# A change to a kernel

A Trainium2 kernel in Tile. Each change is traced through the code before it is run; then its result is given, and at the end why.

## The inputs

The reference program's inputs, by name, type and shape:

~~~text
x: float32 [2, 1024, 256]
ctx_1024: float32 [2, 77, 256]
L0_attn_Wq: float32 [256, 1024]
L0_attn_Wk: float32 [256, 1024]
L0_attn_Wv: float32 [256, 1024]
L0_attn_Wo: float32 [1024, 256]
L0_attn_W_feat: float32 [64, 128]
L0_xattn_Wq: float32 [256, 256]
L0_xattn_Wk: float32 [256, 256]
L0_xattn_Wv: float32 [256, 256]
L0_xattn_lambda_q1: float32 [8]
L0_xattn_lambda_q2: float32 [8]
L0_xattn_lambda_k1: float32 [8]
L0_xattn_lambda_k2: float32 [8]
L0_ffn_gate_w: float32 [16, 256]
L0_ffn_e_bias: float32 [16]
L0_ffn_gate_proj: float32 [16, 128, 256]
L0_ffn_up_proj: float32 [16, 128, 256]
L0_ffn_down_proj: float32 [16, 256, 128]
L0_ffn_shared_gate_w: float32 [128, 256]
L0_ffn_shared_up_w: float32 [128, 256]
L0_ffn_shared_down_w: float32 [256, 128]
~~~

## The kernel

This version passes the check below. Parts that the changes do not touch are left out, as marked.

~~~python
import math
from contextlib import ExitStack
import concourse.bass as bass
import concourse.tile as tile
from concourse import mybir
from concourse.bass import ts
from concourse.masks import make_identity
from concourse._compat import with_exitstack
FP = mybir.dt.float32
FR = mybir.dt.float32r
BF = mybir.dt.bfloat16
HP = mybir.dt.float16
I32 = mybir.dt.int32
U32 = mybir.dt.uint32
AF = mybir.ActivationFunctionType
ALU = mybir.AluOpType
AX = mybir.AxisListType
P = 128
B, T, D = 2, 1024, 256
BLK = 512
NBLK = B * T // BLK
BPB = T // BLK
NT = BLK // P
KC = D // P
H, HD, NF = 16, 64, 128
NPAIR = H // 2
QP = 2
EPS_DEN = 1e-6
NCTX = 77
XH, XHALF, XDH = 16, 8, 16
LAMBDA_INIT = 0.8
NSTK, SR, SH = 8, 32, 4
VCH = -(-XH // 2 * NCTX // P)
VLAST = XH // 2 * NCTX - (VCH - 1) * P
XU = 2
VHD = 3
NE, INTER = 16, 128
TOP_K = 4
GROUPS = ((0, 3), (3, 4))
TMAX = max((b - a) * NT for a, b in GROUPS)
NG, EPG = 4, 4
TOPK_GROUP, SCALING = 2, 2.5
LN_EPS = 1e-5
NTAB = SH + VCH * VHD + P + 2 * TMAX
FMAX = 3.4028234663852886e38
def bc(ap, shape):
    return ap.to_broadcast(shape)
def halves(h):
    return slice(h * HD, (h + 1) * HD), slice((1 - h) * HD, (2 - h) * HD)
@with_exitstack
def decoder_layer(
    ctx: ExitStack,
    tc: tile.TileContext,
    x, xT, ctxT,
    a_wq, a_wk, a_wv, a_wo, a_wf,
    x_wqT, x_wkT, x_wvT, lq1, lq2, lk1, lk2,
# ... lines 57 to 59 left out
):
    nc = tc.nc
    PSUM = bass.MemoryType.PSUM
    const = ctx.enter_context(tc.tile_pool(name="const", bufs=1))
    psum = ctx.enter_context(tc.tile_pool(name="psum", bufs=2, space=PSUM))
    BANKS = {"pj": 2, "nm": 2, "x": 4}
    PS = {
        "pj": "pv ppq ppk pfqp pfkpT pat pk pxg py",
        "nm": "pn pS pyT po pgu",
        "x": "s pkx pvx pt pq pd pxo pl pgs pso pc ptok",
    }
    PS = {n: tag for tag, names in PS.items() for n in names.split()}
    def ps(shape, name):
        tag = PS[name]
        return psum.tile(shape, FP, tag=tag, name=name, bufs=BANKS[tag])
    xs = [const.tile([P, NT, D], FP, name=f"xs{i}") for i in range(NBLK)]
    ident = const.tile([P, P], FP, name="ident")
    make_identity(nc, ident)
    causal = const.tile([P, P], FP, name="causal")
    nc.gpsimd.memset(causal, 1.0)
    nc.gpsimd.affine_select(
        out=causal, in_=causal, pattern=[[1, P]], compare_op=ALU.is_ge,
        fill=0.0, base=0, channel_multiplier=-1,
    )
    lnf = const.tile([P, 1], FP, name="lnf")
    nc.gpsimd.memset(lnf, -0.5 * math.log(NF))
    mhalf = const.tile([P, NT], FP, name="mhalf")
    nc.gpsimd.memset(mhalf, -0.5)
    before = const.tile([P, NE, NE], FP, name="before")
# ... lines 89 to 93 left out
    tab = const.tile([P, NTAB], FP, name="tab")
    nc.sync.dma_start(out=tab, in_=tables)
    own = tab[:, 0:SH]
    vown = tab[:, SH : SH + VCH * VHD].rearrange("p (c h) -> p c h", h=VHD)
    at = SH + VCH * VHD
    col, thr = tab[:, at : at + P], tab[:, at + P : at + P + TMAX]
    tokf = tab[:, at + P + TMAX :]
    tok = const.tile([P, TMAX], HP, name="tok")
    nc.vector.tensor_copy(tok, tokf)
    ones = const.tile([P, P], BF, name="ones")
    nc.gpsimd.memset(ones, 1.0)
    tri = const.tile([P, P], BF, name="tri")
# ... lines 106 to 110 left out
    bias = const.tile([P, NE], FP, name="bias")
    lam4 = const.tile([P, 4, XHALF], FP, name="lam4")
# ... lines 113 to 115 left out
    def split(hi, lo, src):
        nc.vector.tensor_copy(hi, src)
        nc.gpsimd.tensor_tensor(lo, src, hi.bitcast(FP), ALU.subtract)
    def mm3(out, terms):
        passes = []
        for (lh, ll), (rh, rl) in terms:
            passes += [(lh, rh), (lh, rl), (ll, rh)]
        for n, (l, r) in enumerate(passes):
            nc.tensor.matmul(
                out, l, r, start=(n == 0), stop=(n == len(passes) - 1)
            )
    def layernorm(xb, n, who):
        mv = stats.tile([P, n, 2], FP, tag=f"mv{who}", name="mv")
        for t in range(n):
            st = stats.tile([P, 6], FP, tag=f"st{who}", name="st")
            nc.vector.bn_stats(st, xb[:, t, :])
            nc.vector.bn_aggr(mv[:, t, :], st)
        ve = stats.tile([P, n], FP, tag=f"ve{who}", name="ve")
        nc.vector.tensor_scalar(ve, mv[:, :, 1], LN_EPS, None, ALU.add)
        rstd = stats.tile([P, n], FP, tag=f"rstd{who}", name="rstd")
        nc.gpsimd.tensor_tensor(rstd, ve, mhalf[:, 0:n], ALU.pow)
        shift = stats.tile([P, n], FP, tag=f"shift{who}", name="shift")
        nc.vector.scalar_tensor_tensor(
            shift, mv[:, :, 0], -1.0, rstd, ALU.mult, ALU.mult
        )
        for t in range(n):
            nc.scalar.activation(
                xb[:, t, :], xb[:, t, :], AF.Identity,
                scale=rstd[:, t : t + 1], bias=shift[:, t : t + 1],
            )
    stats = ctx.enter_context(tc.tile_pool(name="st", bufs=2))
    w2 = ctx.enter_context(tc.tile_pool(name="w2", bufs=1))
    pb = ctx.enter_context(tc.tile_pool(name="pb", bufs=2))
    dram = ctx.enter_context(
        tc.tile_pool(name="dram", bufs=1, space=bass.MemoryType.DRAM)
    )
    p1 = ExitStack()
    w1 = p1.enter_context(tc.tile_pool(name="w1", bufs=1))
    pa = p1.enter_context(tc.tile_pool(name="pa", bufs=2))
    ph = p1.enter_context(tc.tile_pool(name="ph", bufs=3))
    wf_raw = w1.tile([P, NF], FP, name="wf_raw")
    nc.sync.dma_start(out=wf_raw[0:HD, :], in_=a_wf)
    nc.sync.dma_start(out=wf_raw[HD:P, :], in_=a_wf)
    wf = []
    for h in range(2):
        mine, other = halves(h)
        w = w1.tile([P, NF], FP, name=f"wf{h}")
        nc.vector.tensor_copy(w[mine, :], wf_raw[mine, :])
        nc.gpsimd.memset(w[other, :], -0.5)
        wf.append(w)
    def load_xT(i):
        h = pa.tile([P, KC, BLK], FR, tag="xTh", name=f"xTh{i}", bufs=1)
        l = pa.tile([P, KC, BLK], FR, tag="xTl", name=f"xTl{i}", bufs=1)
        for kc in range(KC):
            raw = pa.tile([P, BLK], FP, tag="raw", name=f"xraw{i}", bufs=2)
            nc.sync.dma_start(out=raw, in_=xT[ts(kc, P), ts(i, BLK)])
            split(h[:, kc, :], l[:, kc, :], raw)
        return h, l
    def load_x(i):
        nc.sync.dma_start(
            out=xs[i], in_=x[ts(i, BLK), :].rearrange("(t p) d -> p t d", p=P)
        )
    def load_w(src, rows, cols, shape, tag, name, bufs):
        raw = pa.tile(shape, FP, tag="raw", name=f"{name}r", bufs=2)
        nc.sync.dma_start(
            out=raw, in_=src[rows, cols].rearrange("(c p) n -> p c n", p=P)
        )
        h = pa.tile(shape, FR, tag=f"{tag}h", name=f"{name}h", bufs=bufs)
        l = pa.tile(shape, FR, tag=f"{tag}l", name=f"{name}l", bufs=bufs)
        split(h, l, raw)
        return h, l
    def values(xTb, wvh):
        vx = pa.tile([P, NT, 2 * QP, HD + 1], FP, tag="vx", name="vx")
        nc.gpsimd.memset(vx[:, :, :, HD : HD + 1], 1.0)
        for c2 in range(NT // 2):
            pv = ps([P, 2, 2 * QP * HD], "pv")
            for cc in range(2):
                c = 2 * c2 + cc
                mm3(pv[:, cc, :], [
                    ((xTb[0][:, kc, ts(c, P)], xTb[1][:, kc, ts(c, P)]),
                     (wvh[0][:, kc, :], wvh[1][:, kc, :])) for kc in range(KC)
                ])
            nc.scalar.copy(
                vx[:, ts(c2, 2), :, 0:HD], pv.rearrange("p c (h d) -> p c h d", d=HD)
            )
        return vx
    def stacks(xTb, w, nm):
        pp = ps([P, BLK], f"pp{nm}")
        mm3(pp, [((w[0][:, kc, :], w[1][:, kc, :]),
                  (xTb[0][:, kc, :], xTb[1][:, kc, :])) for kc in range(KC)])
        out = []
        for h in range(2):
            mine, other = halves(h)
            s = pa.tile([P, BLK], FP, tag="st", name=f"{nm}s{h}", bufs=6)
            nc.scalar.copy(s[mine, :], pp[mine, :])
            nc.scalar.activation(s[other, :], pp[mine, :], AF.Square)
            out.append(s)
        return out
    def feature(s, h, nm):
        pf = ps([P, BLK], f"pf{nm}")
        nc.tensor.matmul(pf, wf[h], s, start=True, stop=True)
        f = ph.tile([P, BLK], FP, tag=nm, name=nm, bufs=4 if nm == "qp" else 2)
        nc.scalar.activation(f, pf, AF.Exp, bias=lnf)
        return f
    def inside(qp, kpT, last):
        pat = ps([P, NT, P], "pat")
        for c in range(NT):
            nc.tensor.matmul(
                pat[:, c, :], kpT[:, ts(c, P)], qp[:, ts(c, P)], start=True, stop=True
            )
        at = ph.tile([P, NT, P], FP, tag="at", name="at", bufs=2)
        nc.vector.scalar_tensor_tensor(
            at, pat, FMAX, bc(causal.unsqueeze(1), [P, NT, P]), ALU.min, ALU.mult
        )
        n = NT - 1 if last else NT
        pk = ps([P, NT, NF], "pk")
        for c in range(n):
            nc.tensor.transpose(pk[:, c, :], kpT[:, ts(c, P)], ident)
        kp = ph.tile([P, NT, NF], FP, tag="kp", name="kp", bufs=2)
        nc.scalar.copy(kp[:, 0:n, :], pk[:, 0:n, :])
        return at, kp
    state = [None] * NPAIR
    def outputs(pr, first, last, qps, ats, kps, vx, yTh, yTl):
        hp = pr % QP
        y = pa.tile([P, NT, 2 * HD], FP, tag="y", name="y", bufs=1)
        for c2 in range(NT // 2):
            pn = ps([P, 2, 2, HD + 1], "pn")
            for cc in range(2):
                c = 2 * c2 + cc
                S = None if first and c == 0 else state[pr]
                if not (last and c == NT - 1):
                    pS = ps([P, 2, HD + 1], "pS")
                    for h in range(2):
                        nc.tensor.matmul(
                            pS[:, h, :], kps[h][:, c, :], vx[:, c, 2 * hp + h, :],
                            start=True, stop=True,
                        )
                    kept = {"tag": f"S{pr}", "bufs": 1} if c == NT - 1 else {"tag": "S"}
                    Sn = pa.tile([P, 2, HD + 1], FP, name=f"S{pr}", **kept)
                    if S is None:
                        nc.vector.tensor_copy(Sn, pS)
                    else:
                        nc.vector.tensor_tensor(Sn, pS, S, ALU.add)
                    state[pr] = Sn
                for h in range(2):
                    nc.tensor.matmul(
                        pn[:, cc, h, :], ats[h][:, c, :], vx[:, c, 2 * hp + h, :],
                        start=True, stop=(S is None),
                    )
                    if S is not None:
                        nc.tensor.matmul(
                            pn[:, cc, h, :], qps[h][:, ts(c, P)], S[:, h, :],
                            start=False, stop=True,
                        )
            den = stats.tile([P, 2, 2], FP, tag="den", name="den")
            nc.vector.tensor_scalar(den, pn[:, :, :, HD], EPS_DEN, None, ALU.add)
            rec = stats.tile([P, 2, 2], FP, tag="rec", name="rec")
            nc.vector.reciprocal(rec, den)
            nc.vector.tensor_tensor(
                y[:, ts(c2, 2), :].rearrange("p c (h d) -> p c h d", h=2),
                pn[:, :, :, 0:HD],
                bc(rec.unsqueeze(3), [P, 2, 2, HD]),
                ALU.mult,
            )
        return y
    def turned(pr, y, yTh, yTl):
        hp = pr % QP
        pyT = ps([P, NT, P], "pyT")
        for c in range(NT):
            nc.tensor.transpose(pyT[:, c, :], y[:, c, :], ident)
        pyT = pyT.rearrange("p c t -> p (c t)")
        nc.scalar.copy(yTh[:, hp, :], pyT)
        nc.vector.tensor_tensor(
            yTl[:, hp, :], pyT, yTh[:, hp, :].bitcast(FP), ALU.subtract
        )
    def projected(i, qt, yTh, yTl):
        woh = load_w(a_wo, ts(qt, QP * P), ALL, [P, QP, D], "wo", f"wo{qt}", 1)
        for t2 in range(NT // 2):
            po = ps([P, 2, D], "po")
            for tt in range(2):
                t = 2 * t2 + tt
                mm3(po[:, tt, :], [
                    ((yTh[:, hp, ts(t, P)], yTl[:, hp, ts(t, P)]),
                     (woh[0][:, hp, :], woh[1][:, hp, :]))
                    for hp in range(QP)
                ])
            nc.vector.tensor_tensor(
                xs[i][:, ts(t2, 2), :], po, xs[i][:, ts(t2, 2), :], ALU.add
            )
        if qt == NPAIR // QP - 1:
            layernorm(xs[i], NT, "a")
    ALL = slice(0, D)
    def attention():
        made = {}
        def first_part(i, pr):
            if pr == 0:
                made["x"] = load_xT(i)
                load_x(i)
            wqk = [
                load_w(w, ALL, ts(pr, P), [P, KC, P], f"w{nm}", f"w{nm}{pr}", 2)
                for w, nm in ((a_wq, "q"), (a_wk, "k"))
            ]
            made["stacks"] = [
                stacks(made["x"], w, nm) for w, nm in zip(wqk, ("q", "k"))
            ]
            if pr % QP == 0:
                qt = pr // QP
                wvh = load_w(
                    a_wv, ALL, ts(qt, QP * P), [P, KC, QP * P], "wv", f"wv{qt}", 1
                )
                made["vx"] = values(made["x"], wvh)
        order = [(i, pr) for i in range(NBLK) for pr in range(NPAIR)]
        first_part(*order[0])
        behind = None
        for n, (i, pr) in enumerate(order):
            first = i % BPB == 0
            last = i % BPB == BPB - 1
            (qst, kst), vx = made["stacks"], made["vx"]
            feats = [
                (feature(qst[h], h, "qp"), feature(kst[h], h, "kpT")) for h in range(2)
            ]
            if behind is not None:
                turned(*behind[1])
                if behind[0] is not None:
                    projected(*behind[0])
            ats, kps = zip(*[inside(*feats[h], last) for h in range(2)])
            if n + 1 < len(order):
                first_part(*order[n + 1])
            if pr % QP == 0:
                yTh = pa.tile([P, QP, BLK], FR, tag="yTh", name="yTh", bufs=1)
                yTl = pa.tile([P, QP, BLK], FR, tag="yTl", name="yTl", bufs=1)
            y = outputs(
                pr, first, last, [f[0] for f in feats], ats, kps, vx, yTh, yTl
            )
            done = (i, pr // QP, yTh, yTl) if pr % QP == QP - 1 else None
            behind = (done, (pr, y, yTh, yTl))
            yield i
        turned(*behind[1])
        projected(*behind[0])
    def load2(src, n, name):
        t = w2.tile([P, KC, n], FP, name=name)
        nc.sync.dma_start(out=t, in_=src.rearrange("(kc p) n -> p kc n", p=P))
        return t
    def cross_weights():
        xwq = w2.tile([P, KC, D], FP, name="xwq")
        nc.sync.dma_start(out=xwq, in_=x_wqT.rearrange("(kc p) n -> p kc n", p=P))
        lprod = w2.tile([P, 2, XHALF], FP, name="lprod")
        nc.vector.tensor_tensor(lprod, lam4[:, 0:2, :], lam4[:, 2:4, :], ALU.mult)
        lsum = w2.tile([P, 2], FP, name="lsum")
        nc.vector.tensor_reduce(lsum, lprod, AX.X, ALU.add)
        lexp = w2.tile([P, 2], FP, name="lexp")
        nc.scalar.activation(lexp, lsum, AF.Exp)
        nlam = w2.tile([P, 1], FP, name="nlam")
        nc.vector.tensor_scalar(
            nlam, lexp[:, 1:2], lexp[:, 0:1], LAMBDA_INIT, ALU.subtract, ALU.subtract
        )
        return xwq, nlam
    def context(b):
        cT = pb.tile([P, KC, NCTX], FP, tag="cT", name="cT", bufs=1)
        nc.sync.dma_start(out=cT, in_=ctxT[b].rearrange("(kc p) n -> p kc n", p=P))
        xwk = pb.tile([P, KC, D], FP, tag="e", name="xwk")
        nc.sync.dma_start(out=xwk, in_=x_wkT.rearrange("(kc p) n -> p kc n", p=P))
        kq = pb.tile([P, 2, 2, NCTX], FP, tag="t2", name="kq")
# ... lines 379 to 387 left out
        kdr = dram.tile([2, 2, P, NCTX], FP, name=f"kdr{b}")
# ... lines 389 to 392 left out
        kst = pb.tile([P, NSTK, NCTX], FP, tag="e", name="kst")
# ... lines 394 to 398 left out
        kd = w2.tile([P, NSTK, SH, NCTX], FR, tag="kd", name=f"kd{b}")
# ... lines 400 to 404 left out
        xwv = pb.tile([P, KC, D], FP, tag="e", name="xwv")
        nc.sync.dma_start(out=xwv, in_=x_wvT.rearrange("(kc p) n -> p kc n", p=P))
        pv = ps([NCTX, D], "pvx")
        for kc in range(KC):
# ... lines 409 to 411 left out
        vc = pb.tile([NCTX, D], FP, tag="t2", name="vc")
        nc.scalar.copy(vc, pv)
        vdr = dram.tile([2, XH // 2 * NCTX, XDH], FP, name=f"vdr{b}")
# ... lines 415 to 419 left out
        vf = pb.tile([P, 2, VCH, XDH], FP, tag="vf", name="vf", bufs=1)
# ... lines 421 to 429 left out
        vbd = w2.tile([P, 2, VCH, VHD, XDH], FP, tag="vbd", name=f"vbd{b}")
# ... lines 431 to 440 left out
    def transposed(xb, nm):
        xT_ = pb.tile([P, KC, XU * P], FP, tag="xa", name=nm)
        pt = ps([P, KC, XU, P], "pt")
        for kc in range(KC):
            for t in range(XU):
                nc.tensor.transpose(pt[:, kc, t, :], xb[:, t, ts(kc, P)], ident)
        nc.scalar.copy(xT_, pt.rearrange("p k t n -> p k (t n)"))
        return xT_
    def mm(out, terms):
        for n, (l, r) in enumerate(terms):
            nc.tensor.matmul(out, l, r, start=(n == 0), stop=(n == len(terms) - 1))
    SCALE = 1.0 / math.sqrt(XHALF)
    def cross_queries(i, u, xwq):
        x1 = transposed(xs[i][:, ts(u, XU), :], "x1")
        n = XU * P
        qx = pb.tile([P, 2, 2, n], FP, tag="e", name="qx")
# ... lines 457 to 461 left out
        qdr = dram.tile([2, 2, P, n], FP, name=f"qdr{i}{u}")
# ... lines 463 to 466 left out
        qst = pb.tile([P, NSTK, n], FR, tag="qst", name="qst", bufs=2)
# ... lines 468 to 473 left out
    def cross_weigh(qst, g, kd, nlam):
        e = pb.tile([P, XH, NCTX], FP, tag="e", name="e")
        mx = stats.tile([P, XH], FP, tag="mx", name="mx")
        for m in range(NSTK // 2):
            s = ps([P, SH, NCTX], "s")
            nc.tensor.matmul(
                s, qst[:, g * NSTK // 2 + m, :], kd[:, g * NSTK // 2 + m],
                start=True, stop=True,
            )
            hs = ts(m, SH)
            nc.vector.tensor_reduce(mx[:, hs], s, AX.X, ALU.max)
            nc.vector.tensor_tensor(
                e[:, hs, :], s, bc(mx[:, hs].unsqueeze(2), [P, SH, NCTX]), ALU.subtract
            )
        nc.scalar.activation(e, e, AF.Exp, scale=SCALE)
        den = stats.tile([P, XH], FP, tag="xden", name="xden")
        nc.vector.tensor_reduce(den, e, AX.X, ALU.add)
        r = stats.tile([P, XH], FP, tag="xr", name="xr", bufs=3)
        nc.vector.reciprocal(r, den)
        r2 = r.rearrange("p (h s) -> p h s", s=2)
        c = stats.tile([P, XH // 2], FP, tag="xc", name="xc")
        nc.vector.scalar_tensor_tensor(
            c, r2[:, :, 1], nlam, den.rearrange("p (h s) -> p h s", s=2)[:, :, 0],
            ALU.mult, ALU.mult,
        )
        e2 = e.rearrange("p (h s) n -> p h s n", s=2)
        d = pb.tile([P, XH // 2, NCTX], FP, tag="d", name="d")
        n = XH // 4
        for h in range(n):
            nc.vector.scalar_tensor_tensor(
                d[:, h, :], e2[:, h, 1, :], c[:, h : h + 1], e2[:, h, 0, :],
                ALU.mult, ALU.add,
            )
        nc.gpsimd.tensor_tensor(
            d[:, n:], e2[:, n:, 1, :], bc(c[:, n:].unsqueeze(2), [P, XH // 2 - n, NCTX]),
            ALU.mult,
        )
        nc.gpsimd.tensor_tensor(d[:, n:], d[:, n:], e2[:, n:, 0, :], ALU.add)
        return d.rearrange("p h n -> p (h n)"), r2[:, :, 0]
    def cross_out(i, t, g, d, r, vbd):
        parts = []
        for c0, c1 in ((0, 4), (4, VCH)):
            pd = ps([P, 4, P], "pd")
            dT = pb.tile([P, 4, P], FP, tag="t2", name="dT")
            rows = P if c1 < VCH else VLAST
            for c in range(c0, c1):
                nc.tensor.transpose(
                    pd[0:rows, c - c0, :], d[:, c * P : c * P + rows], ident
                )
            nc.scalar.copy(dT[0:rows, 0 : c1 - c0, :], pd[0:rows, 0 : c1 - c0, :])
            parts += [(c, rows, dT[0:rows, c - c0, :]) for c in range(c0, c1)]
        po = ps([P, XH // 2 * XDH], "pxo")
        for c, rows, dTc in parts:
            h0 = c * P // NCTX
            nh = (c * P + rows - 1) // NCTX - h0 + 1
            nc.tensor.matmul(
                po[:, h0 * XDH : (h0 + nh) * XDH], dTc,
                vbd[0:rows, g, c, 0:nh, :].rearrange("p h d -> p (h d)"),
                start=(c == 0), stop=(c == VCH - 1), skip_group_check=True,
            )
        o = stats.tile([P, XH // 2, XDH], FP, tag="xo", name="xo")
        nc.vector.tensor_tensor(
            o, po.rearrange("p (h d) -> p h d", d=XDH),
            bc(r.unsqueeze(2), [P, XH // 2, XDH]), ALU.mult,
        )
        xb = xs[i][:, t, ts(g, XH // 2 * XDH)]
        nc.vector.tensor_tensor(xb, o.rearrange("p h d -> p (h d)"), xb, ALU.add)
    def moe_weights(pool):
        gw = pool.tile([P, KC, NE], FP, name="gw")
        nc.sync.dma_start(out=gw, in_=gate_wT.rearrange("(kc p) n -> p kc n", p=P))
        sh = pool.tile([P, 3, D], FP, name="sh")
        for kc in range(KC):
            nc.sync.dma_start(out=sh[:, kc, 0:INTER], in_=sgT[ts(kc, P), :])
            nc.sync.dma_start(out=sh[:, kc, INTER:D], in_=suT[ts(kc, P), :])
        nc.sync.dma_start(out=sh[:, KC, :], in_=sdT)
        return gw, sh
    def rank(val, n, tag):
        other = bc(val.unsqueeze(2), [P, XU, n, n])
        mine = bc(val.unsqueeze(3), [P, XU, n, n])
        eq = pb.tile([P, XU, n, n], FP, tag="t2", name="eq")
        gt = pb.tile([P, XU, n, n], FP, tag="t2", name="gt")
        nc.vector.tensor_tensor(eq, other, mine, ALU.is_equal)
        nc.vector.tensor_tensor(
            eq, eq, bc(before[:, 0:n, 0:n].unsqueeze(1), [P, XU, n, n]), ALU.mult
        )
        nc.vector.tensor_tensor(gt, other, mine, ALU.is_gt)
        nc.vector.tensor_tensor(gt, gt, eq, ALU.add)
        rk = stats.tile([P, XU, n], FP, tag=tag, name=tag)
        nc.vector.tensor_reduce(rk, gt, AX.X, ALU.add)
        return rk
    def route(i, u, gw, shared, batch):
        xb = xs[i][:, ts(u, XU), :]
        at = (i - batch["block"]) * NT + u * XU
        made = {}
        def logits():
            layernorm(xb, XU, "x")
            nc.sync.dma_start(
                out=batch["x2"][ts(at // XU, XU * P), :].rearrange("(t p) d -> p t d", p=P),
                in_=xb,
            )
            x2 = transposed(xb, "x2")
            pl = ps([P, XU, NE], "pl")
            for t in range(XU):
                mm(pl[:, t, :], [(x2[:, kc, ts(t, P)], gw[:, kc, :]) for kc in range(KC)])
            made["x2"], made["pl"] = x2, pl
        def ranks():
            pl = made["pl"]
            sc = stats.tile([P, XU, NE], FP, tag="sc", name="sc")
            nc.scalar.activation(sc, pl, AF.Exp, scale=-1.0)
            nc.vector.tensor_scalar(sc, sc, 1.0, None, ALU.add)
            nc.vector.reciprocal(sc, sc)
            v = stats.tile([P, XU, NE], FP, tag="v", name="v")
            nc.vector.tensor_tensor(v, sc, bc(bias.unsqueeze(1), [P, XU, NE]), ALU.add)
            NTG = XU * NG
            vp = v.rearrange("p t (g a b) -> p (t g) a b", g=NG, b=2)
            mm = stats.tile([P, NTG, 2, 2], FP, tag="mm", name="mm")
            nc.vector.tensor_tensor(mm[:, :, 0, :], vp[:, :, :, 0], vp[:, :, :, 1], ALU.max)
            nc.vector.tensor_tensor(mm[:, :, 1, :], vp[:, :, :, 0], vp[:, :, :, 1], ALU.min)
            tops = stats.tile([P, 3, NTG], FP, tag="tops", name="tops")
# ... lines 593 to 596 left out
            gs = stats.tile([P, XU, NG], FP, tag="gs", name="gs")
# ... lines 598 to 601 left out
            gmask = stats.tile([P, XU, NG], FP, tag="gmask", name="gmask")
            nc.vector.tensor_scalar(gmask, grk, float(TOPK_GROUP), None, ALU.is_lt)
            tmp = stats.tile([P, XU, NE], FP, tag="tmp", name="tmp")
# ... lines 605 to 614 left out
            ws = stats.tile([P, XU], FP, tag="ws", name="ws")
            nc.vector.tensor_reduce(ws, w, AX.X, ALU.add)
            nc.vector.tensor_scalar(ws, ws, 1e-20, None, ALU.add)
            wr = stats.tile([P, XU], FP, tag="wr", name="wr")
# ... lines 619 to 622 left out
            nc.vector.tensor_scalar(
                batch["sel"][:, tsl, :], erk, float(TOP_K), None, ALU.is_lt
            )
        def shared_expert():
            x2 = made["x2"]
            n = XU * P
            pg = ps([P, 2, n], "pgs")
            for g in range(2):
                mm(pg[:, g, :], [(shared[:, kc, ts(g, P)], x2[:, kc, :])
                                 for kc in range(KC)])
            hid = gated(pg[:, 0, :], pg[:, 1, :], pb, "s", [P, n])
            po = ps([P, XU, D], "pso")
            for t in range(XU):
                mm(po[:, t, :], [(hid[:, ts(t, P)], shared[:, KC, :])])
            nc.vector.scalar_tensor_tensor(xb, po, 0.5, xb, ALU.mult, ALU.add)
        return [logits, shared_expert, ranks]
    def gated(g, u, pool, tag, shape, bufs=1):
        th = pool.tile(shape, FP, tag=f"{tag}th", name=f"{tag}th", bufs=bufs)
        nc.scalar.activation(th, g, AF.Tanh, scale=0.5)
        nc.vector.scalar_tensor_tensor(th, th, 1.0, g, ALU.add, ALU.mult)
        nc.vector.tensor_tensor(th, th, u, ALU.mult)
        return th
    def new_group(b):
        n = (GROUPS[b][1] - GROUPS[b][0]) * NT
        slots = n * TOP_K + NE
        return {
            "block": GROUPS[b][0], "n": n, "slots": slots,
            "x2": dram.tile([n * P, D], FP, name=f"x2d{b}"),
            "y": dram.tile([slots * P, D], FP, name=f"yd{b}"),
            "w": pb.tile([P, n, NE], FP, tag=f"bw{b}", name="bw", bufs=1),
            "rank": pb.tile([P, n, NE], FP, tag=f"brank{b}", name="brank", bufs=1),
            "sel": pb.tile([P, n, NE], BF, tag=f"bsel{b}", name="bsel", bufs=1),
        }
    def dispatch(batch):
        sel, erk = batch["sel"], batch["rank"]
        n, slots = batch["n"], batch["slots"]
        pc = ps([P, n + 1, NE], "pc")
        nc.tensor.matmul(
            pc[:, 0:n, :], tri, sel, start=True, stop=False, skip_group_check=True
# ... lines 662 to 672 left out
        cmp = pb.tile([P, NE, n], FP, tag="t2", name="dcmp")
# ... lines 674 to 677 left out
        nt = stats.tile([P, NE], FP, tag="nt", name="nt")
        nc.vector.tensor_reduce(nt, cmp, AX.X, ALU.add)
        bf = pb.tile([P, NE, NE], FP, tag="t2", name="dbf")
# ... lines 681 to 683 left out
        t0 = stats.tile([P, NE], FP, tag="t0", name="t0")
        nc.vector.tensor_reduce(t0, bf, AX.X, ALU.add)
        t1 = stats.tile([P, NE], FP, tag="t1", name="t1")
        nc.vector.tensor_tensor(t1, t0, nt, ALU.add)
        ec = pb.tile([1, slots, NE], FP, tag="e", name="dec")
# ... lines 689 to 692 left out
        ef = stats.tile([1, slots], FP, tag="ef", name="ef")
        nc.vector.tensor_reduce(ef, ec, AX.X, ALU.add)
        ei = pb.tile([1, slots], I32, tag="ei", name="ei")
# ... lines 696 to 699 left out
        pos = pb.tile([P, n, NE], FP, tag="dpos", name="dpos", bufs=1)
# ... lines 701 to 704 left out
        oh = pb.tile([P, n, NE], FP, tag="doh", name="doh", bufs=1)
        pw = pb.tile([P, n, NE], FP, tag="dpw", name="dpw", bufs=1)
        slot = pb.tile([P, TOP_K, n], FP, tag="dslot", name="dslot", bufs=1)
        wk = pb.tile([P, TOP_K, n], FP, tag="dwk", name="dwk")
# ... lines 709 to 714 left out
        si = pb.tile([P, TOP_K, n], I32, tag="dsi", name="dsi")
        nc.vector.tensor_copy(si, slot)
        batch["slot"] = si
        sd = pb.tile([P, TOP_K, n], I32, tag="dsd", name="dsd", bufs=1)
        nc.vector.tensor_scalar(sd, si, 7, None, ALU.arith_shift_right)
        sf = pb.tile([P, TOP_K, n], FP, tag="dsf", name="dsf", bufs=1)
        nc.vector.tensor_copy(sf, sd)
        sj = pb.tile([P, TOP_K, n], FP, tag="dsj", name="dsj", bufs=1)
# ... lines 723 to 726 left out
        for k in range(TOP_K):
            for t0_ in range(0, n, NT):
                tt = slice(t0_, t0_ + NT)
                oj = pb.tile([P, NT, P], HP, tag="doj", name="doj")
                nc.vector.tensor_tensor(
                    oj, bc(col.unsqueeze(1), [P, NT, P]),
                    bc(sj[:, k, tt].unsqueeze(2), [P, NT, P]), ALU.is_equal,
                )
                om = pb.tile([P, NT, slots], HP, tag="dom", name="dom")
                nc.vector.tensor_tensor(
                    om, bc(col[:, 0:slots].unsqueeze(1), [P, NT, slots]),
                    bc(sf[:, k, tt].unsqueeze(2), [P, NT, slots]), ALU.is_equal,
                )
                nc.gpsimd.tensor_tensor(
                    om, om, bc(tok[:, tt].unsqueeze(2), [P, NT, slots]), ALU.mult
                )
                for t in range(NT):
                    nc.tensor.matmul(
                        pt, oj[:, t, :], om[:, t, :],
                        start=(k + t0_ + t == 0),
                        stop=(k == TOP_K - 1 and t0_ + t == n - 1),
                    )
        ti = pb.tile([P, slots], I32, tag="dti", name="dti")
        nc.vector.tensor_copy(ti, pt)
        batch["token"] = ti
    def combine(batch):
        for t in range(batch["n"]):
            i, ti = batch["block"] + t // NT, t % NT
            xb = xs[i][:, ti : ti + 1, :]
            for k in range(TOP_K):
                yk = pe.tile([P, D], FP, tag="yk", name="yk", bufs=8)
                nc.gpsimd.indirect_dma_start(
                    out=yk, out_offset=None, in_=batch["y"],
                    in_offset=bass.IndirectOffsetOnAxis(
                        ap=batch["slot"].bitcast(U32)[:, k, t : t + 1], axis=0
                    ),
                )
                nc.vector.scalar_tensor_tensor(
                    xb[:, 0, :], yk, batch["wk"][:, k, t : t + 1], xb[:, 0, :],
                    ALU.mult, ALU.add,
                )
            layernorm(xb, 1, "c")
            nc.sync.dma_start(out=out[ts(i * NT + ti, P), :], in_=xb[:, 0, :])
            yield
    def cross(i, ctxb, batch):
        kd, vbd = ctxb
        def weigh(u, n):
            if n == 0:
                qsts[u] = cross_queries(i, u, xwq)
                return
            t, g = u * XU + (n - 1) // 2, (n - 1) % 2
            d, r = cross_weigh(qsts[u][:, :, ts(t % XU, P)], g, kd, nlam)
            waiting[u].append(lambda: cross_out(i, t, g, d, r, vbd))
        def units():
            unit = [stages(u) for u in range(NT // XU)]
            for u in unit:
                next(u)
                yield
            lag = 1
            for n in range(20):
                for j, u in enumerate(unit):
                    if n >= j * lag and next(u, None) is not None:
                        yield
        def stages(u):
            weigh(u, 0)
            yield True
            for n in range(1, 1 + 2 * XU):
                weigh(u, n)
                if len(waiting[u]) > 1:
                    waiting[u].pop(0)()
                yield True
            waiting[u].pop(0)()
            yield True
            for part in route(i, u, gw, shared, batch):
                part()
                yield True
        qsts, waiting = {}, ([], [])
        yield from units()
    def experts(batch):
        xgs, xts, hids, gus, dns, regs = {}, {}, {}, {}, {}, {}
        def gather(s):
            xg = pe.tile([P, 2, D], FP, tag="xg", name="xg", bufs=4)
            for j in range(2):
                nc.gpsimd.indirect_dma_start(
                    out=xg[:, j, :], out_offset=None, in_=batch["x2"],
                    in_offset=bass.IndirectOffsetOnAxis(
                        ap=batch["token"].bitcast(U32)[:, 2 * s + j : 2 * s + j + 1],
                        axis=0,
                    ),
                )
            xgs[s] = xg
        def turn(s):
            xg = xgs.pop(s)
            px = ps([P, 2, KC, P], "pxg")
            for j in range(2):
                for kc in range(KC):
                    nc.tensor.transpose(px[:, j, kc, :], xg[:, j, ts(kc, P)], ident)
            xts[s] = pe.tile([P, 2, KC, P], FP, tag="xgT", name="xgT", bufs=3)
            nc.scalar.copy(xts[s], px)
        def load(s):
# ... lines 827 to 833 left out
            for j in range(2):
                r = regs[s // EL][2 * (s % EL) + j]
                gu = pe.tile([P, KC, D], FP, tag="gu", name="gu", bufs=12)
# ... lines 837 to 840 left out
                dn = pe.tile([P, D], FP, tag="dn", name="dn", bufs=12)
# ... lines 842 to 846 left out
        def up(s):
            xT_, gu = xts.pop(s), gus.pop(s)
            pg = ps([P, 2, 2, P], "pgu")
            for j in range(2):
                for h in range(2):
                    mm(pg[:, h, j, :], [(gu[j][:, kc, ts(h, INTER)], xT_[:, j, kc, :])
                                        for kc in range(KC)])
            hids[s] = gated(pg[:, 0], pg[:, 1], pe, "e", [P, 2, P], 2)
        def down(s):
            hid, dn = hids.pop(s), dns.pop(s)
            py = ps([P, 2, D], "py")
            for j in range(2):
                mm(py[:, j, :], [(hid[:, j, :], dn[j])])
            y = pe.tile([P, 2, D], FP, tag="ey", name="ey", bufs=3)
            nc.scalar.copy(y, py)
            nc.sync.dma_start(
                out=batch["y"][ts(s, 2 * P), :].rearrange("(j p) d -> p j d", p=P), in_=y
            )
        EL = 4
        n = batch["slots"] // 2
        for s in range(n + 4):
            for stage, ahead in ((load, 0), (gather, 0), (turn, 2), (up, 3), (down, 4)):
                if 0 <= s - ahead < n:
                    stage(s - ahead)
            yield
    def behind(i):
        if i % BPB == 0:
            made["ctx"] = context(i // BPB)
        b = [i < g[1] for g in GROUPS].index(True)
        yield from cross(i, made["ctx"], groups[b])
        if i == GROUPS[b][1] - 1:
            dispatch(groups[b])
            moe.append(experts(groups[b]))
            moe.append(combine(groups[b]))
            yield
    def step(work, due):
        while due >= 1 and work:
            if next(work[0], work) is work:
                work.pop(0)
            else:
                due -= 1
        return due if work else 0.0
    made, moe, side = {}, [], []
    main = attention()
    due = 0.0
    for i in range(NBLK):
        if i == 1:
            xwq, nlam = cross_weights()
            gw, shared = moe_weights(w2)
            groups = [new_group(b) for b in range(len(GROUPS))]
        if i > 0:
            side.append(behind(i - 1))
        for _ in range(NPAIR):
            next(main)
            due = step(side, due + 2.5)
    next(main, None)
    p1.close()
    step(side, 100)
    pe = ctx.enter_context(tc.tile_pool(name="pe", bufs=2))
    side.append(behind(NBLK - 1))
    due = 0.0
    while side:
        step(side, 1)
        due = step(moe, due + 1.2)
    last, rest = moe[-2:], moe[:-2]
    due = 0.0
    while last:
        step(last, 1)
        due = step(rest, due + 1)
_ATTN = ["L0_attn_Wq", "L0_attn_Wk", "L0_attn_Wv", "L0_attn_Wo", "L0_attn_W_feat"]
_LAM = [f"L0_xattn_lambda_{s}" for s in ("q1", "q2", "k1", "k2")]
def kernel(**inputs):
# ... lines 919 to 922 left out
    x = a["x"].reshape(B * T, D)
    args = {"x": x, "xT": x.T, "ctxT": a["ctx_1024"].transpose(0, 2, 1)}
    for n in _ATTN:
        args[n] = a[n]
# ... lines 927 to 950 left out
    for name, v in args.items():
        v = np.ascontiguousarray(v)
        arrays[f"in_{name}"] = v
        aps.append(
            nc.dram_tensor(
# ... lines 956 to 958 left out
    aps.append(nc.dram_tensor("out_0", (B * T, D), FP, kind="ExternalOutput").ap())
# ... lines 960 to 964 left out
~~~

## The check

Each version is built for the chip and then run in the instruction-level simulator with its race detector on. The run must end, and the outputs must be finite and agree with the reference within bounds. A version can fail by a data race, a semaphore race, a deadlock, NaN or inf, wrong values, a read of memory that it has not written, or a refusal by the build. The simulator fills memory that was never written with NaN and refuses most reads of bytes that still belong to an earlier tile. Tile gives a tile its slot at its first write; tiles of one tag take their slots in the order in which the code first writes them, while other ready work may be reordered; a deadlock over slots is found when the kernel is built. The race detector takes semaphore waits and drains, with what follows from them, as order. Queue order serves between TensorE's matmuls and transposes, except in the row-tile case below; on another engine it does not order a compute instruction's write after an earlier compute instruction's read, whatever the distance. It also counts as data races, when nothing orders them, two engines on one PSUM bank and 32-partition quadrant, reads included; two matmuls from different row tiles of one tiling mode into one bank and quadrant; and two Pool instructions in which different Q7 cores both read or both write the same 16 partitions, the cores being counted from each operand's start partition. A wait on an engine's compute instruction covers its earlier compute instructions. Most reads of SBUF or PSUM bytes last written under another tensor's name are refused, padding included.

## Change 1, to the kernel above

~~~diff
--- before.py
+++ after.py
@@ -17,10 +17,11 @@
 AX = mybir.AxisListType
 P = 128
 B, T, D = 2, 1024, 256
-BLK = 512
-NBLK = B * T // BLK
-BPB = T // BLK
-NT = BLK // P
+ROW = T // P
+SIZES = (4, 4, 4, 2, 2)
+STARTS = [sum(SIZES[:i]) for i in range(len(SIZES))]
+NBLK = len(SIZES)
+NT = max(SIZES)
 KC = D // P
 H, HD, NF = 16, 64, 128
 NPAIR = H // 2
@@ -36,8 +37,8 @@
 VHD = 3
 NE, INTER = 16, 128
 TOP_K = 4
-GROUPS = ((0, 3), (3, 4))
-TMAX = max((b - a) * NT for a, b in GROUPS)
+GROUPS = ((0, 3), (3, 5))
+TMAX = max(sum(SIZES[a:b]) for a, b in GROUPS)
 NG, EPG = 4, 4
 TOPK_GROUP, SCALING = 2, 2.5
 LN_EPS = 1e-5
@@ -72,7 +73,7 @@
     def ps(shape, name):
         tag = PS[name]
         return psum.tile(shape, FP, tag=tag, name=name, bufs=BANKS[tag])
-    xs = [const.tile([P, NT, D], FP, name=f"xs{i}") for i in range(NBLK)]
+    xs = [const.tile([P, n, D], FP, name=f"xs{i}") for i, n in enumerate(SIZES)]
     ident = const.tile([P, P], FP, name="ident")
     make_identity(nc, ident)
     causal = const.tile([P, P], FP, name="causal")
@@ -163,17 +164,20 @@
         nc.vector.tensor_copy(w[mine, :], wf_raw[mine, :])
         nc.gpsimd.memset(w[other, :], -0.5)
         wf.append(w)
+    def tokens(i):
+        return slice(STARTS[i] * P, (STARTS[i] + SIZES[i]) * P)
     def load_xT(i):
-        h = pa.tile([P, KC, BLK], FR, tag="xTh", name=f"xTh{i}", bufs=1)
-        l = pa.tile([P, KC, BLK], FR, tag="xTl", name=f"xTl{i}", bufs=1)
+        n = SIZES[i] * P
+        h = pa.tile([P, KC, n], FR, tag="xTh", name=f"xTh{i}", bufs=1)
+        l = pa.tile([P, KC, n], FR, tag="xTl", name=f"xTl{i}", bufs=1)
         for kc in range(KC):
-            raw = pa.tile([P, BLK], FP, tag="raw", name=f"xraw{i}", bufs=2)
-            nc.sync.dma_start(out=raw, in_=xT[ts(kc, P), ts(i, BLK)])
+            raw = pa.tile([P, n], FP, tag="raw", name=f"xraw{i}", bufs=2)
+            nc.sync.dma_start(out=raw, in_=xT[ts(kc, P), tokens(i)])
             split(h[:, kc, :], l[:, kc, :], raw)
         return h, l
     def load_x(i):
         nc.sync.dma_start(
-            out=xs[i], in_=x[ts(i, BLK), :].rearrange("(t p) d -> p t d", p=P)
+            out=xs[i], in_=x[tokens(i), :].rearrange("(t p) d -> p t d", p=P)
         )
     def load_w(src, rows, cols, shape, tag, name, bufs):
         raw = pa.tile(shape, FP, tag="raw", name=f"{name}r", bufs=2)
@@ -184,10 +188,10 @@
         l = pa.tile(shape, FR, tag=f"{tag}l", name=f"{name}l", bufs=bufs)
         split(h, l, raw)
         return h, l
-    def values(xTb, wvh):
-        vx = pa.tile([P, NT, 2 * QP, HD + 1], FP, tag="vx", name="vx")
+    def values(xTb, wvh, nt):
+        vx = pa.tile([P, nt, 2 * QP, HD + 1], FP, tag="vx", name="vx")
         nc.gpsimd.memset(vx[:, :, :, HD : HD + 1], 1.0)
-        for c2 in range(NT // 2):
+        for c2 in range(nt // 2):
             pv = ps([P, 2, 2 * QP * HD], "pv")
             for cc in range(2):
                 c = 2 * c2 + cc
@@ -199,58 +203,58 @@
                 vx[:, ts(c2, 2), :, 0:HD], pv.rearrange("p c (h d) -> p c h d", d=HD)
             )
         return vx
-    def stacks(xTb, w, nm):
-        pp = ps([P, BLK], f"pp{nm}")
+    def stacks(xTb, w, nm, n):
+        pp = ps([P, n], f"pp{nm}")
         mm3(pp, [((w[0][:, kc, :], w[1][:, kc, :]),
                   (xTb[0][:, kc, :], xTb[1][:, kc, :])) for kc in range(KC)])
         out = []
         for h in range(2):
             mine, other = halves(h)
-            s = pa.tile([P, BLK], FP, tag="st", name=f"{nm}s{h}", bufs=6)
+            s = pa.tile([P, n], FP, tag="st", name=f"{nm}s{h}", bufs=6)
             nc.scalar.copy(s[mine, :], pp[mine, :])
             nc.scalar.activation(s[other, :], pp[mine, :], AF.Square)
             out.append(s)
         return out
-    def feature(s, h, nm):
-        pf = ps([P, BLK], f"pf{nm}")
+    def feature(s, h, nm, n):
+        pf = ps([P, n], f"pf{nm}")
         nc.tensor.matmul(pf, wf[h], s, start=True, stop=True)
-        f = ph.tile([P, BLK], FP, tag=nm, name=nm, bufs=4 if nm == "qp" else 2)
+        f = ph.tile([P, n], FP, tag=nm, name=nm, bufs=4 if nm == "qp" else 2)
         nc.scalar.activation(f, pf, AF.Exp, bias=lnf)
         return f
-    def inside(qp, kpT, last):
-        pat = ps([P, NT, P], "pat")
-        for c in range(NT):
+    def inside(qp, kpT, last, nt):
+        pat = ps([P, nt, P], "pat")
+        for c in range(nt):
             nc.tensor.matmul(
                 pat[:, c, :], kpT[:, ts(c, P)], qp[:, ts(c, P)], start=True, stop=True
             )
-        at = ph.tile([P, NT, P], FP, tag="at", name="at", bufs=2)
+        at = ph.tile([P, nt, P], FP, tag="at", name="at", bufs=2)
         nc.vector.scalar_tensor_tensor(
-            at, pat, FMAX, bc(causal.unsqueeze(1), [P, NT, P]), ALU.min, ALU.mult
-        )
-        n = NT - 1 if last else NT
-        pk = ps([P, NT, NF], "pk")
+            at, pat, FMAX, bc(causal.unsqueeze(1), [P, nt, P]), ALU.min, ALU.mult
+        )
+        n = nt - 1 if last else nt
+        pk = ps([P, nt, NF], "pk")
         for c in range(n):
             nc.tensor.transpose(pk[:, c, :], kpT[:, ts(c, P)], ident)
-        kp = ph.tile([P, NT, NF], FP, tag="kp", name="kp", bufs=2)
+        kp = ph.tile([P, nt, NF], FP, tag="kp", name="kp", bufs=2)
         nc.scalar.copy(kp[:, 0:n, :], pk[:, 0:n, :])
         return at, kp
     state = [None] * NPAIR
-    def outputs(pr, first, last, qps, ats, kps, vx, yTh, yTl):
+    def outputs(pr, first, last, qps, ats, kps, vx, nt):
         hp = pr % QP
-        y = pa.tile([P, NT, 2 * HD], FP, tag="y", name="y", bufs=1)
-        for c2 in range(NT // 2):
+        y = pa.tile([P, nt, 2 * HD], FP, tag="y", name="y", bufs=1)
+        for c2 in range(nt // 2):
             pn = ps([P, 2, 2, HD + 1], "pn")
             for cc in range(2):
                 c = 2 * c2 + cc
                 S = None if first and c == 0 else state[pr]
-                if not (last and c == NT - 1):
+                if not (last and c == nt - 1):
                     pS = ps([P, 2, HD + 1], "pS")
                     for h in range(2):
                         nc.tensor.matmul(
                             pS[:, h, :], kps[h][:, c, :], vx[:, c, 2 * hp + h, :],
                             start=True, stop=True,
                         )
-                    kept = {"tag": f"S{pr}", "bufs": 1} if c == NT - 1 else {"tag": "S"}
+                    kept = {"tag": f"S{pr}", "bufs": 1} if c == nt - 1 else {"tag": "S"}
                     Sn = pa.tile([P, 2, HD + 1], FP, name=f"S{pr}", **kept)
                     if S is None:
                         nc.vector.tensor_copy(Sn, pS)
@@ -278,10 +282,10 @@
                 ALU.mult,
             )
         return y
-    def turned(pr, y, yTh, yTl):
+    def turned(pr, y, yTh, yTl, nt):
         hp = pr % QP
-        pyT = ps([P, NT, P], "pyT")
-        for c in range(NT):
+        pyT = ps([P, nt, P], "pyT")
+        for c in range(nt):
             nc.tensor.transpose(pyT[:, c, :], y[:, c, :], ident)
         pyT = pyT.rearrange("p c t -> p (c t)")
         nc.scalar.copy(yTh[:, hp, :], pyT)
@@ -290,7 +294,7 @@
         )
     def projected(i, qt, yTh, yTl):
         woh = load_w(a_wo, ts(qt, QP * P), ALL, [P, QP, D], "wo", f"wo{qt}", 1)
-        for t2 in range(NT // 2):
+        for t2 in range(SIZES[i] // 2):
             po = ps([P, 2, D], "po")
             for tt in range(2):
                 t = 2 * t2 + tt
@@ -303,7 +307,7 @@
                 xs[i][:, ts(t2, 2), :], po, xs[i][:, ts(t2, 2), :], ALU.add
             )
         if qt == NPAIR // QP - 1:
-            layernorm(xs[i], NT, "a")
+            layernorm(xs[i], SIZES[i], "a")
     ALL = slice(0, D)
     def attention():
         made = {}
@@ -316,39 +320,41 @@
                 for w, nm in ((a_wq, "q"), (a_wk, "k"))
             ]
             made["stacks"] = [
-                stacks(made["x"], w, nm) for w, nm in zip(wqk, ("q", "k"))
+                stacks(made["x"], w, nm, SIZES[i] * P) for w, nm in zip(wqk, ("q", "k"))
             ]
             if pr % QP == 0:
                 qt = pr // QP
                 wvh = load_w(
                     a_wv, ALL, ts(qt, QP * P), [P, KC, QP * P], "wv", f"wv{qt}", 1
                 )
-                made["vx"] = values(made["x"], wvh)
+                made["vx"] = values(made["x"], wvh, SIZES[i])
         order = [(i, pr) for i in range(NBLK) for pr in range(NPAIR)]
         first_part(*order[0])
         behind = None
         for n, (i, pr) in enumerate(order):
-            first = i % BPB == 0
-            last = i % BPB == BPB - 1
+            nt = SIZES[i]
+            first = STARTS[i] % ROW == 0
+            last = (STARTS[i] + nt) % ROW == 0
             (qst, kst), vx = made["stacks"], made["vx"]
             feats = [
-                (feature(qst[h], h, "qp"), feature(kst[h], h, "kpT")) for h in range(2)
+                (feature(qst[h], h, "qp", nt * P), feature(kst[h], h, "kpT", nt * P))
+                for h in range(2)
             ]
             if behind is not None:
                 turned(*behind[1])
                 if behind[0] is not None:
                     projected(*behind[0])
-            ats, kps = zip(*[inside(*feats[h], last) for h in range(2)])
+            ats, kps = zip(*[inside(*feats[h], last, nt) for h in range(2)])
             if n + 1 < len(order):
                 first_part(*order[n + 1])
             if pr % QP == 0:
-                yTh = pa.tile([P, QP, BLK], FR, tag="yTh", name="yTh", bufs=1)
-                yTl = pa.tile([P, QP, BLK], FR, tag="yTl", name="yTl", bufs=1)
+                yTh = pa.tile([P, QP, nt * P], FR, tag="yTh", name="yTh", bufs=1)
+                yTl = pa.tile([P, QP, nt * P], FR, tag="yTl", name="yTl", bufs=1)
             y = outputs(
-                pr, first, last, [f[0] for f in feats], ats, kps, vx, yTh, yTl
+                pr, first, last, [f[0] for f in feats], ats, kps, vx, nt
             )
             done = (i, pr // QP, yTh, yTl) if pr % QP == QP - 1 else None
-            behind = (done, (pr, y, yTh, yTl))
+            behind = (done, (pr, y, yTh, yTl, nt))
             yield i
         turned(*behind[1])
         projected(*behind[0])
@@ -563,7 +569,7 @@
         return rk
     def route(i, u, gw, shared, batch):
         xb = xs[i][:, ts(u, XU), :]
-        at = (i - batch["block"]) * NT + u * XU
+        at = STARTS[i] - batch["tile"] + u * XU
         made = {}
         def logits():
             layernorm(xb, XU, "x")
@@ -643,10 +649,10 @@
         nc.vector.tensor_tensor(th, th, u, ALU.mult)
         return th
     def new_group(b):
-        n = (GROUPS[b][1] - GROUPS[b][0]) * NT
+        n = sum(SIZES[slice(*GROUPS[b])])
         slots = n * TOP_K + NE
         return {
-            "block": GROUPS[b][0], "n": n, "slots": slots,
+            "tile": STARTS[GROUPS[b][0]], "n": n, "slots": slots,
             "x2": dram.tile([n * P, D], FP, name=f"x2d{b}"),
             "y": dram.tile([slots * P, D], FP, name=f"yd{b}"),
             "w": pb.tile([P, n, NE], FP, tag=f"bw{b}", name="bw", bufs=1),
@@ -751,7 +757,9 @@
         batch["token"] = ti
     def combine(batch):
         for t in range(batch["n"]):
-            i, ti = batch["block"] + t // NT, t % NT
+            at = batch["tile"] + t
+            i = max(j for j in range(NBLK) if STARTS[j] <= at)
+            ti = at - STARTS[i]
             xb = xs[i][:, ti : ti + 1, :]
             for k in range(TOP_K):
                 yk = pe.tile([P, D], FP, tag="yk", name="yk", bufs=8)
@@ -766,7 +774,7 @@
                     ALU.mult, ALU.add,
                 )
             layernorm(xb, 1, "c")
-            nc.sync.dma_start(out=out[ts(i * NT + ti, P), :], in_=xb[:, 0, :])
+            nc.sync.dma_start(out=out[ts(at, P), :], in_=xb[:, 0, :])
             yield
     def cross(i, ctxb, batch):
         kd, vbd = ctxb
@@ -778,7 +786,7 @@
             d, r = cross_weigh(qsts[u][:, :, ts(t % XU, P)], g, kd, nlam)
             waiting[u].append(lambda: cross_out(i, t, g, d, r, vbd))
         def units():
-            unit = [stages(u) for u in range(NT // XU)]
+            unit = [stages(u) for u in range(SIZES[i] // XU)]
             for u in unit:
                 next(u)
                 yield
@@ -800,7 +808,7 @@
             for part in route(i, u, gw, shared, batch):
                 part()
                 yield True
-        qsts, waiting = {}, ([], [])
+        qsts, waiting = {}, [[] for _ in range(SIZES[i] // XU)]
         yield from units()
     def experts(batch):
         xgs, xts, hids, gus, dns, regs = {}, {}, {}, {}, {}, {}
@@ -870,8 +878,8 @@
                     stage(s - ahead)
             yield
     def behind(i):
-        if i % BPB == 0:
-            made["ctx"] = context(i // BPB)
+        if STARTS[i] % ROW == 0:
+            made["ctx"] = context(STARTS[i] // ROW)
         b = [i < g[1] for g in GROUPS].index(True)
         yield from cross(i, made["ctx"], groups[b])
         if i == GROUPS[b][1] - 1:
@@ -907,7 +915,7 @@
     due = 0.0
     while side:
         step(side, 1)
-        due = step(moe, due + 1.2)
+        due = step(moe, due + 2)
     last, rest = moe[-2:], moe[:-2]
     due = 0.0
     while last:
~~~

### Trace

1. The diff, hunk by hunk.
- Constants: BLK and BPB go. ROW=8, SIZES=(4,4,4,2,2), STARTS=[0,4,8,12,14], NBLK=5, NT=4.
- GROUPS becomes ((0,3),(3,5)); TMAX is a sum of sizes.
- `xs`: per-block tile counts.
- `tokens`, `load_xT`, `load_x`: slices from STARTS; tags xTh, xTl, raw.
- `values`, `stacks`, `feature`, `inside`: widths by nt or n; tags vx, st, qp, kpT, at, kp; PSUM tag pj.
- `outputs`: nt bounds; tags y, S, S{pr}.
- `turned`, `projected`, layernorm: nt bounds.
- `attention`: first/last from STARTS; yTh, yTl widths.
- `route`, `new_group`, `combine`: the "tile" key replaces "block"; index `at`.
- `cross`: number of units and the `waiting` lists.
- `behind`: context condition and index.
- Tail: moe rate 1.2 becomes 2.

2. Constants and tables. Groups hold 4+4+4=12 and 2+2=4 tiles, as before (3*4 and 1*4). TMAX=12, so NTAB is unchanged and `tab` keeps its layout. The printed dispatch loop `range(0, n, NT)` gives 0,4,8 and 0. Unprinted lines of dispatch, route and kernel cannot be checked for the old names.

3. Does any block read outside its tokens? Block 3: tokens 1536:1792, raw [P,256], xs[3] [P,2,256]. Block 4: 1792:2048. `xs` still totals 16 tiles of 1 KiB per partition, so space is level. PSUM tiles of 2*128 fp32 take 1 KiB of a 2 KiB bank; each matmul stays in one bank. Closed by the shapes.

4. first and last. Block 0: first. Block 1: (4+4)%8=0, last. Block 2: 8%8=0, first. Block 3: neither. Block 4: 16%8=0, last. Row 1 therefore runs over three blocks, with state carried across two boundaries.

5. State slots: can tag S{pr}, bufs=1, block itself? Block 2, c=3 writes the kept tile A. Block 3, c=0: S=A, `Sn` goes to tag "S", and the pn matmuls read A. c=1: S is the temporary, and `Sn` is kept tile B in A's slot. Every read of A is written in the code before B's first write, and none follows. Block 4, c=0 reads B into a temporary; c=1 is last, so nothing is kept, and pn reads the temporary. No cycle. A kept tile with nt=1 would need its own slot, but no size is 1.

6. Unwritten chunks: block 4, n=1 in `inside`, so kp[:, 0:1] is written; `outputs` reads kps only for c=0. at and qps cover both chunks. Clean.

7. Hand-over at block boundaries. `first_part(*order[n+1])` uses the next block's size for x, stacks and vx; the current qst, kst and vx are captured before it. `behind` carries the old nt, so at (3,0) `turned` runs with nt=4 on block 2's y and yTh. `projected` runs SIZES[2]//2=2 trips. At (4,0) both use 2 tiles. New yTh and yTl are made only after that `projected`. The layernorm with n=2 reads mhalf[:,0:2], inside its 4 columns. Shapes agree.

8. Route and combine indices. Group 1 tile=12: block 3 gives at=0, block 4 gives at=2, hence x2 rows 0:256 and 256:512. Combine, group 0, t=11: at=11, i=2, ti=3. Group 1, t=2: at=14, i=4, ti=0. Output rows ts(at,P) are right for each t that is executed.

9. Cross and behind. One unit for small blocks; `waiting` has one list. Context runs at i=0 (index 0) and i=2 (index 1). b for i=3 and i=4 is 1; dispatch happens at i=2 and i=4. During attention each block grants 8*2.5=20 steps; blocks 0 and 1 need 18 yields, block 2 needs 19, block 3 needs 9. All finish, and `step(side, 100)` drains any rest. `moe` is then [experts0, combine0].

10. The tail has no drain of `rest`: `while last:` ends when `last` is empty. Is all of `rest` executed at the new counts? Yields first. `stages`: 1 + 4 + 1 + 3 = 9. A two-unit block yields 2+16=18; a one-unit block 1+8=9. experts0: slots=64, n=32, range(36) gives 36 yields. combine0: 12. experts1: slots=32, n=16, 20 yields. combine1: 4.

11. Old code, as a check of the counting. behind(3): 18+1=19 yields, the 20th trip pops. Twenty trips at 1.2 give 24, or 23 with rounding. experts0 has 12 or 13 yields left, plus 12 of combine0: 24 or 25. The second loop has 25 trips (20 for experts1; trip 21 pops it and takes combine1's first yield; trips 22-24; trip 25 pops combine1), each giving `rest` one step. 25 covers either count, so the passing version fits with no slack to spare.

12. New code. behind(4): 9 yields, then dispatch and one yield, total 10; trip 11 pops it and leaves `side` empty. `due = step(moe, due + 2)` runs on each of the 11 trips: 22 yields, all from experts0 (s=0..21). At trip 10 experts1 and combine1 are appended, so moe[:-2] is correctly [experts0, combine0].

13. Second loop: still 25 trips, with `due + 1` giving exactly one yield each and a pop costing nothing. Trips 1-14 take experts0 s=22..35. Trip 15 pops experts0 and executes combine0 t=0. Trip 25 executes t=10. combine0 needs t=0..11. 14+12=26 against 25: the body for t=11 never runs.

14. Could another line run it? The printed function ends after that loop, and `_ATTN` follows at once. `moe` is sliced into copies and stepped nowhere else. So `out[ts(11, P), :]`, rows 1408 to 1535, gets no DMA; the other tiles are each written once. The output is declared ExternalOutput and the only printed write is the one in combine.

15. Race and slot side: the missing body only removes gathers into yk and one output DMA; no tile waits on it, and other tags see no new order. The faster 2-step interleaving keeps the xg, gu and ey code order within experts0. No deadlock or race shows in the printed lines.

16. Weighing. The missing combine step is certain on every schedule, since it is decided when the code is traced. The build has no evident ground to refuse an output partly unwritten. 128 rows stay as never-written memory, which the simulator holds as NaN, so the finite check should fail first. Wrong finite values would be the alternative if the output buffer began as zeros. The forecast is NaN in the output.

Verdict before the run: it produces NaN or inf (chance of passing: 4 in 100).

### Result

The version produced NaN or inf.

~~~text
output 0 (2, 1024, 256): relative error nan (under 2e-2 is asked for); farthest at (1, 384, 0): nan for -0.5698845982551575; 32768 of 524288 elements are not finite
~~~

## Trying a fix

Step 13 found it: `combine0` never runs t=11. Batch 1, row 384 is flat row 1408, where `out[ts(11, P), :]` begins, and 32768 is 128 rows of 256. A repair must drain `rest`; a drain holds at any rate, while retuning rates would leave the count fragile.

~~~diff
--- before.py
+++ after.py
@@ -922,4 +922,5 @@
         step(last, 1)
         due = step(rest, due + 1)
+    step(rest, 100)
 _ATTN = ["L0_attn_Wq", "L0_attn_Wk", "L0_attn_Wv", "L0_attn_Wo", "L0_attn_W_feat"]
 _LAM = [f"L0_xattn_lambda_{s}" for s in ("q1", "q2", "k1", "k2")]
~~~

After the 25 trips `rest` holds only `combine0` with t=11 to run, so `step(rest, 100)` executes that body and pops the generator. Its four gathers follow `combine1` in the order of tag `yk`, whose earlier tiles all have their reads written. No tile is added outside existing tags, so space stays level. The message counts no other non-finite element. The remaining risk is wrong values that the NaN result hid, likely only in left-out lines. Chance of passing: 93 in 100.

The patched version passed the check.

The run confirms that nothing else in the version fails the check; a chip run was not made. The patch cures the fault, since `step(rest, 100)` writes the missing body, and adds no order beyond the place of that body behind `combine1`. It gives up no part of the change. Its bound of 100 covers even the full 36 + 12 = 48 yields of `rest`, so "a drain holds at any rate" is true at these sizes.

## Why change 1 failed

The rule comes from the code: the last loop, `while last:`, stops when `last` is empty, and whatever remains in `rest` is dropped. What protected the passing kernel was the count alone: its last block had two units, and the 20 trips of `while side:` at 1.2 left 24 or 25 steps for the 25 that the last loop grants. The store is absent from the program, so a chip would also return 128 rows without a result (not run).

The trace in hindsight. Steps 10 to 14 decided it, and their counts hold when recounted. A detail of step 15 is false. It says "the missing body only removes gathers into yk and one output DMA", but the body also holds the four `scalar_tensor_tensor` additions into `xb` and a `layernorm`. Its conclusion is unaffected. The result settles step 16's alternative of finite wrong values: the unwritten output held NaN. Step 2 left the unprinted parts of `dispatch`, `route` and `kernel` open, and the NaN hid the error of the finite elements. The patched version differs only in the drain and passes, which settles both for the check.

To carry over. When block sizes or step rates change in a kernel whose generators are interleaved by hand, count the yields each loop grants against those each generator needs, and check whether a final loop that watches one list leaves another unfinished.
